# A change to a kernel

A Trainium2 kernel in raw Bass. Each change is traced through the code before it is run; then its result is given, and at the end why.

## The inputs

From the reference program:

~~~python
kernel_name = 'mk_macaron_d1_jaxref_r8_aea259'
_drawn_inputs = setup_inputs
def setup_inputs(seed: int=0):
    np.random.seed(seed)
    _w = jnp.asarray
    def _L0_attn_setup():
        import jax, jax.numpy as jnp
        import numpy as np
        NUM_HEADS = 16
        key = jax.random.key(seed)
        ks = jax.random.split(key, 11)
        B, S, D = (4, 128, 128)
        M = 128
        hd = D // NUM_HEADS
        s = 0.02
        return {'x': jax.random.normal(ks[0], (B, S, D), jnp.float32), 'Wq': jax.random.normal(ks[1], (D, D), jnp.float32) * s, 'bq': jax.random.normal(ks[2], (D,), jnp.float32) * s, 'Wk': jax.random.normal(ks[3], (D, D), jnp.float32) * s, 'bk': jax.random.normal(ks[4], (D,), jnp.float32) * s, 'Wv': jax.random.normal(ks[5], (D, D), jnp.float32) * s, 'bv': jax.random.normal(ks[6], (D,), jnp.float32) * s, 'Wo': jax.random.normal(ks[7], (D, D), jnp.float32) * s, 'bo': jax.random.normal(ks[8], (D,), jnp.float32) * s, 'rel_k': jax.random.normal(ks[9], (2 * M + 1, hd), jnp.float32), 'rel_v': jax.random.normal(ks[10], (2 * M + 1, hd), jnp.float32)}
    _L0_attn_in = _L0_attn_setup()
    def _L0_ffn_setup():
        import jax, jax.numpy as jnp
        import numpy as np
        HIDDEN = 128
        INTER = 512
        key = jax.random.key(seed)
        k1, k2, k3, k4, k5 = jax.random.split(key, 5)
        hidden_states = jax.random.normal(k1, (4, 256, HIDDEN), dtype=jnp.float32)
        W1 = jax.random.normal(k2, (HIDDEN, INTER), dtype=jnp.float32) * (1.0 / np.sqrt(HIDDEN))
        b1 = jax.random.normal(k3, (INTER,), dtype=jnp.float32) * 0.02
        W2 = jax.random.normal(k4, (INTER, HIDDEN), dtype=jnp.float32) * (1.0 / np.sqrt(INTER))
        b2 = jax.random.normal(k5, (HIDDEN,), dtype=jnp.float32) * 0.02
        return {'hidden_states': hidden_states, 'W1': W1, 'b1': b1, 'W2': W2, 'b2': b2}
    _L0_ffn_in = _L0_ffn_setup()
    _d = {'L0_attn_x': _L0_attn_in['x'], 'L0_attn_Wq': _L0_attn_in['Wq'], 'L0_attn_bq': _L0_attn_in['bq'], 'L0_attn_Wk': _L0_attn_in['Wk'], 'L0_attn_bk': _L0_attn_in['bk'], 'L0_attn_Wv': _L0_attn_in['Wv'], 'L0_attn_bv': _L0_attn_in['bv'], 'L0_attn_Wo': _L0_attn_in['Wo'], 'L0_attn_bo': _L0_attn_in['bo'], 'L0_attn_rel_k': _L0_attn_in['rel_k'], 'L0_attn_rel_v': _L0_attn_in['rel_v'], 'L0_ffn_W1': _L0_ffn_in['W1'], 'L0_ffn_b1': _L0_ffn_in['b1'], 'L0_ffn_W2': _L0_ffn_in['W2'], 'L0_ffn_b2': _L0_ffn_in['b2']}
    _x0 = _d['L0_attn_x']
    _d['L0_attn_x'] = jax.random.normal(jax.random.fold_in(jax.random.key(seed), 1), (8, 512, 128), dtype=_x0.dtype)
    del _x0
    return _d
def setup_inputs(seed=0):
    import zlib
    import numpy as np
    out = dict(_drawn_inputs(seed))
    spreads = {}
    factors = {'L0_attn_Wq': 6.465,
     'L0_attn_bq': 8.0,
     'L0_attn_Wk': 8.0,
     'L0_attn_bk': 8.0,
     'L0_attn_Wv': 7.096,
     'L0_attn_bv': 8.0,
     'L0_attn_bo': 3.181,
     'L0_attn_rel_k': 5.117,
     'L0_ffn_b1': 5.104,
     'L0_ffn_b2': 3.433}
    for name, (base, spread) in spreads.items():
        noise = np.random.default_rng([zlib.crc32(name.encode()), seed]).standard_normal(out[name].shape)
        drawn = base * np.exp(spread * noise) if base else spread * noise
        out[name] = jnp.asarray(drawn.astype(out[name].dtype))
    for name, factor in factors.items():
        out[name] = (out[name] * factor).astype(out[name].dtype)
    return out
~~~

## The kernel

This version passes the check below. Parts that the changes do not touch are left out, as marked.

~~~python
from contextlib import ExitStack
import numpy as np
import concourse.bass as bass
from concourse import mybir
F32 = mybir.dt.float32
BF16 = mybir.dt.bfloat16
ALU = mybir.AluOpType
ACT = mybir.ActivationFunctionType
AX = mybir.AxisListType
RMAX = bass.bass_isa.ReduceOp.max
P = 128
B, S, D = 8, 512, 128
H, HD = 16, 8
INTER = 512
REL = 128
NC = S // P
UQ = 32
UPG = P // UQ
UPB = S // UQ
COLS = H * UQ
EPS = 1e-5
SCALE = float(HD) ** -0.5
PAIRS = [(0, 0), (0, 1), (0, 2), (1, 0), (1, 1), (1, 2), (2, 0), (2, 1)]
NP = len(PAIRS)
Q_ROWS = [slice(0, 3), slice(3, 6), slice(6, 8)]
K_ROWS = [slice(0, 7, 3), slice(1, 8, 3), slice(2, 6, 3)]
HALF = NP * HD
TR0, TRW = 512, 1024
TV0 = 2 * P - 1
TVW = 3 * P
OCT = 8
NO = P // OCT
SUM_ROW = 3 * HD
def seat(h):
    return (h // 3, h % 3, 0) if h < 12 else (h - 12, 0, 1)
BY_QUADRANT = sorted(range(H), key=lambda h: (seat(h)[2], seat(h)[1], seat(h)[0]))
UP, DOWN = 1, 2
LAST_T = 3 * NC
KEYS, QUERIES, VALUES = LAST_T + 1, LAST_T + 2, LAST_T + 3
NSTAGE = LAST_T + 4
def by_act(k):
    return sum(1 for s in range(k + 1) if s <= LAST_T and s % 3 != DOWN or s in (KEYS, QUERIES))
ACT_STAGES = by_act(NSTAGE - 1)
def stages_at(t):
    if t % 2 == 0 and 2 <= t <= 2 * NC + 2:
        return [(3 * t // 2 - 3,), (3 * t // 2 - 2,), (3 * t // 2 - 1,)]
    return [(), (VALUES,) if t == VALUES_AT else (), ()]
NORMS = NC + 1
VALUES_AT = 2 * NC + 3
K_SLOT = 2 * NC + 3
Q_SLOT = 2 * NC + 3
QEO_SLOT = Q_SLOT + 2
V_RAW_SLOT = VALUES_AT + 1
V_SLOT = 3
TAIL = 10
def constants():
    p = np.arange(P)
    ident = np.eye(P, dtype=np.float32)
    sel = np.zeros((P, 3, 32), np.float32)
    for place in range(3):
        sel[p, place, HD * place + p % HD] = 1
    spread = np.zeros((P, 2, P), np.float32)
    for region in range(2):
        place = (p % 32) // HD if region == 0 else 0 * p
        spread[p - p % 32 + SUM_ROW + np.where(place < 3, place, 0), region, p] = 1
    own = np.zeros((P, 2, OCT), np.float32)
    own[p, p // 64, 7 - (p % 64) // 8] = 1
    part = np.zeros((P, 3), np.float32)
    part[p, [PAIRS[r % NP][1] for r in p]] = 1
    return np.ascontiguousarray(np.concatenate(
        [ident, spread.reshape(P, -1), sel.reshape(P, -1), own.reshape(P, -1), part], axis=1))
CW = constants().shape[1]
ZEROED = 7
def build(nc, x, wqT, wkT, wvT, woT, bq, bk, bv, bo, relkT, relv, w1, b1, w2, b2, cst, out):
    with ExitStack() as ctx:
        def sb(name, shape, dt=F32):
            return ctx.enter_context(nc.sbuf_tensor(name, shape, dt))
        def ps(name, shape):
            return ctx.enter_context(nc.psum_tensor(name, shape, F32))
        def sem(name):
            return ctx.enter_context(nc.semaphore(name))
        stack_k = nc.dram_tensor("stack_k", (2, H, HD, NP, S), BF16).ap()
        stack_q = nc.dram_tensor("stack_q", (2, H, HD, NP, S), BF16).ap()
        stack_qe = nc.dram_tensor("stack_qe", (2, H, HD, NP, S), BF16).ap()
        stack_qo = nc.dram_tensor("stack_qo", (2, H, HD, NP, S), BF16).ap()
        relv_ext = nc.dram_tensor("relv_ext", (2 * TV0 + 1, HD), F32).ap()
        w1_sb = sb("w1_sb", [P, INTER])
        w2_sb = sb("w2_sb", [P, NC, D])
        wq_sb, wk_sb, wv_sb = (sb(n, [P, D]) for n in ("wq_sb", "wk_sb", "wv_sb"))
        wo_sb = sb("wo_sb", [P, 2, D])
        b1_sb = sb("b1_sb", [P, NC])
        bq_sb, bk_sb = sb("bq_sb", [P, 1]), sb("bk_sb", [P, 1])
        bv_sb, bo_sb, b2_sb = sb("bv_sb", [P, D]), sb("bo_sb", [P, D]), sb("b2_sb", [P, D])
        b2_half = sb("b2_half", [P, D])
        relv_far = sb("relv_far", [P, 2, HD])
        cst_sb = sb("cst_sb", [P, CW])
        ident = cst_sb[:, 0:P]
        spread = cst_sb[:, P:3 * P].rearrange("p (a b) -> p a b", a=2)
        sel = cst_sb[:, 3 * P:3 * P + 96].rearrange("p (a b) -> p a b", a=3)
        own = cst_sb[:, 3 * P + 96:3 * P + 96 + 2 * OCT].rearrange("p (a b) -> p a b", a=2)
        part = cst_sb[:, 3 * P + 96 + 2 * OCT:CW]
        tr = sb("tr", [P, TRW], BF16)
        tv = sb("tv", [P, TVW * HD])
        x_in = sb("x_in", [P, NC, D])
# ... lines 105 to 119 left out
        qf, kf = sb("qf", [P, S]), sb("kf", [P, S])
        qp, kp = sb("qp", [P, 3, S], BF16), sb("kp", [P, 3, S], BF16)
# ... lines 122 to 129 left out
        mtmp = sb("mtmp", [P, 2, H, UQ])
        mx = [sb(f"mx{i}", [P, COLS]) for i in range(2)]
        mall = [sb(f"mall{i}", [P, COLS]) for i in range(2)]
        rown = sb("rown", [P, H, P])
        trf = rown[:, 0:TRW // P, :].rearrange("p a b -> p (a b)")
        trr = rown[:, TRW // P:2 * TRW // P, :].rearrange("p a b -> p (a b)")
        trp = mtmp[:, 0].rearrange("p h q -> p (h q)").bitcast(BF16)
        o_sb, rden, attT = (sb(n, [P, 2, P]) for n in ("o_sb", "rden", "attT"))
        ps_s = ps("ps_s", [P, NC * COLS])
        ps_r = ps("ps_r", [P, 512])
        ps_o = ps("ps_o", [P, 512])
        ps_a = ps("ps_a", [P, 512])
        ps_b = ps("ps_b", [P, 512])
        c_loaded = sem("c_loaded")
# ... lines 144 to 155 left out
        q_split, k_split = sem("q_split"), sem("k_split")
# ... lines 157 to 159 left out
        k_stored, q_stored = sem("k_stored"), sem("q_stored")
# ... lines 161 to 166 left out
        shifted = sem("shifted")
        exped = sem("exped")
        v_used = sem("v_used")
        rel_done = sem("rel_done")
        masked = sem("masked")
        o_done = sem("o_done")
        o_copied, spread_done = sem("o_copied"), sem("spread_done")
        wo_zeroed, ones_set = sem("wo_zeroed"), sem("ones_set")
        rden_made, att_made = sem("rden_made"), sem("att_made")
        post_mm = sem("post_mm")
        x2_made = sem("x2_made")
        xn3T_made, h3_made = sem("xn3T_made"), sem("h3_made")
        xf_made, fin_made = sem("xf_made"), sem("fin_made")
# ... lines 180 to 182 left out
        out_t = out.rearrange("b (t p) d -> b t p d", p=P)
        loads = [
            (w1_sb[:], w1), (w2_sb[:], w2.rearrange("(c p) d -> p c d", p=P)),
            (wq_sb[:], wqT), (wk_sb[:], wkT), (wv_sb[:], wvT),
            (b1_sb[:], b1), (bq_sb[:], bq), (bk_sb[:], bk),
            (bv_sb[:], bv), (bo_sb[:], bo), (b2_sb[:], b2), (cst_sb[:], cst),
        ]
        NEARW = 2 * REL + 1
# ... lines 191 to 193 left out
                loads.append((trf[HALF * n + NP * d:HALF * n + NP * (d + 1), j0:j0 + NEARW],
                              relkT[d:d + 1, :].to_broadcast([NP, NEARW])))
        far_rows = [relv[0:1, :], relv[2 * REL:2 * REL + 1, :]]
        N_LOADS = len(loads) + 3 + 8
        block = ctx.enter_context(nc.Block())
        def every_batch(e, body, tail):
            body(0, 0, True)
            with e.Fori(0, (B - 2) // 2) as n:
                body(2 * n + 1, 1, True)
                body(2 * n + 2, 0, True)
            body(B - 1, 1, False)
            tail(B - 1)
        def at_least(e, s, n):
            if not isinstance(n, int) or n > 0:
                e.wait_ge(s, n)
        def stands_alone(e):
            e.sem_inc(wait_held, 1)
        def live(G):
            return not isinstance(G, int) or 0 <= G < B * NC
        @block.sync
        def _(sp):
            sp.dma_start(x_in[:], x_t[0]).then_inc(x_loaded, 16)
            mid = TV0 - REL
            sp.dma_start(relv_ext[mid:mid + NEARW, :], relv).then_inc(ext_made, 16)
            sp.dma_start(relv_ext[0:mid, :], bass.AP(relv.tensor, 0, [[0, mid], [1, HD]])).then_inc(ext_made, 16)
            sp.dma_start(relv_ext[mid + NEARW:, :],
                         bass.AP(relv.tensor, 2 * REL * HD, [[0, mid], [1, HD]])).then_inc(ext_made, 16)
            for dst, src in loads:
                sp.dma_start(dst, src).then_inc(c_loaded, 16)
            sp.wait_ge(wo_zeroed, 1)
            for quad in range(4):
                sp.dma_start(wo_sb[32 * quad:32 * quad + SUM_ROW, 0, :],
                             woT[SUM_ROW * quad:SUM_ROW * (quad + 1), :]).then_inc(c_loaded, 16)
                sp.dma_start(wo_sb[32 * quad:32 * quad + HD, 1, :],
                             woT[4 * SUM_ROW + HD * quad:4 * SUM_ROW + HD * (quad + 1), :]).then_inc(c_loaded, 16)
            for n in range(2):
                sp.dma_start(relv_far[:, n, :],
                             bass.AP(relv.tensor, n * 2 * REL * HD, [[0, P], [1, HD]])).then_inc(c_loaded, 16)
            sp.wait_ge(ext_made, 48)
            sp.dma_start(tv[:], bass.AP(relv_ext.tensor, 0, [[HD, P], [1, TVW * HD]])).then_inc(c_loaded, 16)
            def store_stacks(b, par):
                at_least(sp, k_split, 4 * b + 4)
                for i, pairs in enumerate(K_ROWS):
                    sp.dma_start(stack_k[par].rearrange("h d c s -> (h d) c s")[:, pairs],
                                 kp[:, i:i + 1, :].to_broadcast([P, len(range(NP)[pairs]), S])).then_inc(k_stored, 16)
                at_least(sp, qeo_made, b + 1)
                for i, pairs in enumerate(Q_ROWS):
                    for dst, src in ((stack_q, qp), (stack_qe, qe), (stack_qo, qo)):
                        sp.dma_start(dst[par].rearrange("h d c s -> (h d) c s")[:, pairs],
                                     src[:, i:i + 1, :].to_broadcast([P, len(range(NP)[pairs]), S])
                                     ).then_inc(q_stored, 16)
                sp.wait_ge(k_stored, 48 * (b + 1))
                for hp in range(2):
                    sp.dma_start(k2[par][HALF * hp:HALF * hp + HALF],
                                 stack_k[par].rearrange("(a hp) d c s -> hp (d c) a s", hp=2)[hp]).then_inc(k_ready, 16)
                sp.wait_ge(q_stored, 144 * (b + 1))
            def load_queries(b, par, g):
                at_least(sp, scored, 4 * UPG * (NC * b + g - 1))
                q = slice(P * g, P * g + P)
                for hp in range(2):
                    rows = slice(HALF * hp, HALF * hp + HALF)
                    sp.dma_start(qh[rows, g % 2].rearrange("r (a hp) q -> r hp a q", hp=2)[:, hp],
                                 stack_q[par].rearrange("(a hp) d c s -> hp (d c) a s", hp=2)[hp][:, :, q]
                                 ).then_inc(q_ready[g % 2], 16)
                    sp.dma_start(qq[rows, g % 2],
                                 (stack_qe, stack_qo)[hp][par].rearrange("h d c s -> (d c) h s")[:, :, q]
                                 ).then_inc(q_ready[g % 2], 16)
            def store_out(b, back):
                G = NC * b - back
                if not live(G):
                    return
                at_least(sp, fin_made, G + 1)
                stands_alone(sp)
                bb, g = b - (back + NC - 1) // NC, (-back) % NC
                sp.dma_start(out_t[bb, g], out_sb[g % 2][:]).then_inc(out_stored[g % 2], 16)
# ... lines 269 to 272 left out
            def body(b, par, more):
                if more:
                    at_least(sp, x1_made, 2 * NC * (b + 1))
                    stands_alone(sp)
                    sp.dma_start(x_in[:], x_t[b + 1]).then_inc(x_loaded, 16)
                store_out(b, 3)
                load_queries(b, par, 2)
                store_out(b, 2)
                load_queries(b, par, 3)
                store_out(b, 1)
                if more:
                    store_stacks(b + 1, 1 - par)
                    load_queries(b + 1, 1 - par, 0)
                store_out(b, 0)
                if more:
                    load_queries(b + 1, 1 - par, 1)
            def tail(b):
                for back in (-1, -2, -3):
                    store_out(b, back)
                for i in range(2):
                    sp.wait_ge(out_stored[i], 16 * B * NC // 2)
            every_batch(sp, body, tail)
        @block.tensor
        def _(pe):
            def stage(b, k):
                n = NSTAGE * b + k
                m, part_k = divmod(k, 3)
                if k <= LAST_T and part_k == 0:
                    if m == 0:
                        at_least(pe, v_made, b)
                    else:
                        at_least(pe, xn_made[1], NC * b + m)
                    if m < NC:
                        at_least(pe, xn_made[0], NC * b + m + 1)
                else:
                    at_least(pe, pre_act, ACT_STAGES * b + by_act(k - 1))
                if k == VALUES:
                    for c in range(NC):
                        mm = pe.matmul(ps_a[:, P * c:P * c + P], xn2T[:, P * c:P * c + P], wv_sb[:],
                                       start=True, stop=True)
                elif k > LAST_T:
                    mm = pe.matmul(ps_a[:], (wk_sb if k == KEYS else wq_sb)[:], xn2T[:], start=True, stop=True)
                elif part_k == 0:
                    if m < NC:
                        mm = pe.transpose(ps_a[:, 0:P], xn1[:], ident)
                    if m > 0:
                        mm = pe.transpose(ps_a[:, P:2 * P], xn2[:], ident)
                elif part_k == UP:
                    for i in range(NC):
                        mm = pe.matmul(ps_a[:, P * i:P * i + P], w1_sb[:, P * i:P * i + P], xn1T[:],
                                       start=True, stop=True)
                else:
                    for i in range(NC):
                        mm = pe.matmul(ps_a[:, 0:D], hT[:, i, :], w2_sb[:, i, :], start=(i == 0), stop=(i == NC - 1))
                mm.then_inc(pre_mm, 1)
# ... lines 328 to 354 left out
            def values(b, g, G, half):
                if half == 0:
                    at_least(pe, exped, UPG * (G + 1))
                    at_least(pe, o_copied, G)
                if g == 0:
                    at_least(pe, v_laid, 8 * b + 4 * half + 4)
                for c in range(2 * half, 2 * half + 2):
                    v = v_far if abs(c - g) > 1 else v_pad
                    for n, h in enumerate(BY_QUADRANT):
                        quad, _, region = seat(h)
                        mm = pe.matmul(ps_o[32 * quad:32 * quad + 32, P * region:P * region + P], v[:, c, h, :],
                                       w[g % 2][:, c, h, :], start=(c == 0 and n < 4), stop=False,
                                       skip_group_check=True)
                if half == 1:
                    mm.then_inc(v_used, 1)
            def spread_sums(G):
                at_least(pe, o_copied, G + 1)
                at_least(pe, fin_made, G)
                for region in range(2):
                    mm = pe.matmul(ps_b[:, P * region:P * region + P], spread[:, region, :], o_sb[:, region, :],
                                   start=True, stop=True)
                mm.then_inc(spread_done, 1)
            def relative(g, G, half, ops=range(NO // 4)):
                at_least(pe, masked, 2 * G + half)
                at_least(pe, exped, UPG * G + 2 * (half + 1))
                for op in ops:
                    near = [c for c in range(NC) if abs(c - g) <= 1]
                    for c in near:
                        for jj in range(2):
                            oc = NO // 2 * half + 2 * op + jj
                            i0 = P * (c - g) - OCT * oc + TV0 - (OCT - 1)
                            mm = pe.matmul(ps_r[64 * jj:64 * jj + 64, P * op:P * op + P],
                                           tv[:, HD * i0:HD * (i0 + OCT)],
                                           w[g % 2][:, c, :, OCT * oc:OCT * oc + OCT],
                                           start=(c == near[0]), stop=(c == near[-1]))
                if ops[-1] == NO // 4 - 1:
                    mm.then_inc(rel_done, 1)
            def select(G):
                at_least(pe, masked, 2 * G + 2)
                for h in BY_QUADRANT:
                    quad, place, region = seat(h)
                    mm = pe.matmul(ps_o[32 * quad:32 * quad + 32, P * region:P * region + P], sel[:, place, :],
                                   rown[:, h, :], start=False, stop=(region == 1), skip_group_check=True)
                mm.then_inc(o_done, 1)
            def after(G, k):
                if k == 0:
                    at_least(pe, att_made, G + 1)
                    for region in range(2):
                        mm = pe.matmul(ps_b[:, 0:D], attT[:, region, :], wo_sb[:, region, :],
                                       start=(region == 0), stop=(region == 1))
                elif k == 1:
                    at_least(pe, xn_made[2], G + 1)
                    mm = pe.transpose(ps_b[:, 0:P], xn3[:], ident)
                elif k == 2:
                    at_least(pe, xn3T_made, G + 1)
                    for i in range(NC):
                        mm = pe.matmul(ps_b[:, P * i:P * i + P], w1_sb[:, P * i:P * i + P], xn3T[:],
                                       start=True, stop=True)
                else:
                    at_least(pe, h3_made, G + 1)
                    for i in range(NC):
                        mm = pe.matmul(ps_b[:, 0:D], h3T[:, i, :], w2_sb[:, i, :], start=(i == 0), stop=(i == NC - 1))
                mm.then_inc(post_mm, 1)
            def slot(b, par, t, more):
                g, j = divmod(t, UPG)
                G = NC * b + g
# ... lines 421 to 433 left out
                    if live(G - 2):
                        select(G - 2)
                elif j == 1:
                    if live(G - 2):
                        spread_sums(G - 2)
                    if live(G - 1):
                        relative(vg, G - 1, 0, range(2, NO // 4))
                        values(vb, vg, G - 1, 0)
                elif j == 2:
                    if live(G - 1):
                        values(vb, vg, G - 1, 1)
                    if live(G - 2):
                        after(G - 2, 0)
                else:
                    if live(G - 2):
                        after(G - 2, 1)
                    if live(G - 1):
                        relative(vg, G - 1, 1)
                    if live(G - 2):
                        after(G - 2, 2)
                for k in end:
                    stage(b + 1, k)
            pe.wait_ge(c_loaded, 16 * N_LOADS)
            for k in range(NSTAGE):
                stage(0, k)
            pe.wait_ge(tr_step, 11)
            def body(b, par, more):
                for t in range(UPB):
                    slot(b, par, t, more)
            def tail(b):
                for t in range(UPB, UPB + TAIL):
                    slot(b, 1, t, False)
            every_batch(pe, body, tail)
        @block.scalar
        def _(act):
            def stage(b, k):
                if by_act(k) == by_act(k - 1):
                    return
                at_least(act, pre_mm, NSTAGE * b + k + 1)
                m, part_k = divmod(k, 3)
                if k == KEYS:
                    at_least(act, k_split, 4 * b)
                    ins = act.activation(kf[:], ps_a[:], ACT.Identity, bias=bk_sb[:, 0:1])
                elif k == QUERIES:
                    at_least(act, q_split, 4 * b)
                    ins = act.activation(qf[:], ps_a[:], ACT.Identity, bias=bq_sb[:, 0:1])
                elif part_k == 0:
                    if m < NC:
                        ins = act.copy(xn1T[:], ps_a[:, 0:P])
                    if m > 0:
                        ins = act.copy(xn2T[:, P * (m - 1):P * m], ps_a[:, P:2 * P])
                else:
                    for i in range(NC):
                        ins = act.activation(hT[:, i, :], ps_a[:, P * i:P * i + P], ACT.Relu, bias=b1_sb[:, i:i + 1])
                ins.then_inc(pre_act, 1)
            def evacuate(b, t):
                g, j = divmod(t, UPG)
                u, G = UPB * b + t, NC * b + g
                if j == 0:
                    at_least(act, rel_done, 2 * G - 2)
                for pair in range(2):
                    at_least(act, scored, 4 * u + 2 * pair + 2)
                    dst = w[g % 2][:, 2 * pair:2 * pair + 2, :, UQ * j:UQ * j + UQ].rearrange("p c h q -> p (c h) q")
                    src = ps_s[:, 2 * COLS * pair:2 * COLS * (pair + 1)].rearrange("p (a q) -> p a q", q=UQ)
                    act.copy(dst, src).then_inc(evacuated, 1)
            def exponent(u, t):
                g, j = divmod(t % UPB, UPG)
                at_least(act, shifted, u + 1)
                v = w[g % 2][:, :, :, UQ * j:UQ * j + UQ].rearrange("p c h q -> p (c h) q")
                act.activation(v, v, ACT.Exp, scale=SCALE).then_inc(exped, 1)
            def even_odd(b):
                at_least(act, q_split, 4 * b + 4)
                at_least(act, q_stored, 144 * b)
                for i, dst in enumerate((qe, qo)):
                    ins = act.copy(dst[:].rearrange("p a (s two) -> p a s two", two=2)[:, :, :, i],
                                   qp[:].rearrange("p a (s two) -> p a s two", two=2)[:, :, :, i])
                ins.then_inc(qeo_made, 1)
            def slot(b, t, more):
                g, j = divmod(t, UPG)
                G = NC * b + g
# ... lines 514 to 541 left out
            def body(b, par, more):
                for t in range(UPB):
                    slot(b, t, more)
            def tail(b):
                for t in range(UPB, UPB + TAIL):
                    slot(b, t, False)
            every_batch(act, body, tail)
        @block.vector
        def _(dve):
            def statistics(i, n, src):
                dve.bn_stats(st[:, i, :], src).then_inc(stats[i], 1)
                at_least(dve, stats[i], 2 * n + 1)
                stands_alone(dve)
                dve.bn_aggr(mv[:, i, :], st[:, i, :]).then_inc(stats[i], 1)
            def normalise(i, src, dst):
                dve.tensor_scalar(dst, src, mv[:, i, 0:1], rstd[:, i:i + 1],
                                  ALU.subtract, ALU.mult).then_inc(xn_made[i], 1)
# ... lines 559 to 577 left out
            def norm_apply(b, par, m):
                at_least(dve, rstd_made[0], NORMS * b + m + 1)
                if m > 0:
                    normalise(1, x1[par][:, m - 1, :], xn2[:])
                if m < NC:
                    normalise(0, x_in[:, m, :], xn1[:])
            def stage(b, k):
                if k == QUERIES:
                    at_least(dve, pre_act, ACT_STAGES * b + by_act(k))
                    at_least(dve, q_stored, 144 * b)
                    dve.tensor_copy(qp[:, 0, :], qf[:]).then_inc(q_split, 1)
                    at_least(dve, q_split, 4 * b + 1)
                    dve.tensor_tensor(qf[:], qf[:], qp[:, 0, :], ALU.subtract).then_inc(q_split, 1)
                    at_least(dve, q_split, 4 * b + 2)
                    dve.tensor_copy(qp[:, 1, :], qf[:]).then_inc(q_split, 1)
                    at_least(dve, q_split, 4 * b + 3)
                    dve.tensor_tensor(qp[:, 2, :], qf[:], qp[:, 1, :], ALU.subtract).then_inc(q_split, 1)
                elif k == VALUES:
                    at_least(dve, pre_mm, NSTAGE * b + k + 1)
                    at_least(dve, v_laid, 8 * b)
                    dve.tensor_tensor(v_raw[:], ps_a[:].rearrange("p (c d) -> p c d", c=NC),
                                      bv_sb[:].unsqueeze(1).to_broadcast([P, NC, D]), ALU.add).then_inc(v_made, 1)
            def chunk_max(b, t):
                g, j = divmod(t, UPG)
                u = UPB * b + t
                at_least(dve, evacuated, 2 * u + 2)
                v = w[g % 2][:, :, :, UQ * j:UQ * j + UQ]
                at_least(dve, maxed, u)
                dve.tensor_tensor(mtmp[:].rearrange("p c h q -> p (c h) q"),
                                  v[:, 0:2].rearrange("p c h q -> p (c h) q"),
                                  v[:, 2:4].rearrange("p c h q -> p (c h) q"), ALU.max).then_inc(mtmp_made, 1)
                at_least(dve, mtmp_made, u + 1)
                dve.tensor_tensor(mx[t % 2][:], mtmp[:, 0].rearrange("p h q -> p (h q)"),
                                  mtmp[:, 1].rearrange("p h q -> p (h q)"), ALU.max).then_inc(maxed, 1)
            def shift(u, t):
                g, j = divmod(t % UPB, UPG)
                at_least(dve, max_known, u + 1)
                v = w[g % 2][:, :, :, UQ * j:UQ * j + UQ]
                m = mall[t % 2][:].rearrange("p (h q) -> p h q", h=H).unsqueeze(1).to_broadcast([P, NC, H, UQ])
                dve.tensor_tensor(v, v, m, ALU.subtract).then_inc(shifted, 1)
            def mask(G, half):
                at_least(dve, rel_done, 2 * G + half + 1)
                if half == 0:
                    at_least(dve, o_done, G)
                r = ps_r[:].rearrange("p (o h q) -> p h o q", h=H, q=OCT)
                for jj in range(2):
                    dst = rown[:, :, 64 * half:64 * half + 64].rearrange("p h (o j q) -> p h o j q", j=2, q=OCT)[:, :, :, jj]
                    m = own[:, jj, :].unsqueeze(1).unsqueeze(1).to_broadcast([P, H, 4, OCT])
                    ins = dve.tensor_tensor(dst, r, m, ALU.mult)
                ins.then_inc(masked, 1)
            def attention(G):
                at_least(dve, spread_done, G + 1)
                dve.reciprocal(rden[:].rearrange("p r q -> p (r q)"), ps_b[:, 0:2 * P]).then_inc(rden_made, 1)
                at_least(dve, rden_made, G + 1)
                dve.tensor_tensor(attT[:], o_sb[:], rden[:], ALU.mult).then_inc(att_made, 1)
            def residual(G, g, par):
                at_least(dve, post_mm, 4 * G + 1)
                dve.tensor_tensor(xa[:], ps_b[:, 0:D], bo_sb[:], ALU.add).then_inc(x2_made, 1)
                at_least(dve, x2_made, 2 * G + 1)
                dve.tensor_tensor(x2[g % 2][:], xa[:], x1[par][:, g, :], ALU.add).then_inc(x2_made, 1)
                at_least(dve, x2_made, 2 * G + 2)
                statistics(2, G, x2[g % 2][:])
                at_least(dve, stats[2], 2 * G + 2)
                dve.tensor_scalar(var[:, 2:3], mv[:, 2, 1:2], EPS, None, ALU.add).then_inc(var_made[1], 1)
            def finish(G, g, b_last):
                at_least(dve, post_mm, 4 * G + 4)
                dve.scalar_tensor_tensor(out=xf[:], in0=ps_b[:, 0:D], scalar=0.5, in1=x2[g % 2][:],
                                         op0=ALU.mult, op1=ALU.add).then_inc(xf_made, 1)
                at_least(dve, xf_made, G + 1)
                at_least(dve, out_stored[g % 2], 16 * (2 * b_last + g // 2))
                dve.tensor_tensor(out_sb[g % 2][:], xf[:], b2_half[:], ALU.add).then_inc(fin_made, 1)
            def slot(b, par, t, more):
                g, j = divmod(t, UPG)
                G = NC * b + g
                def back(n):
                    q, place = divmod(g - n, NC)
                    return place, (par + q) % 2, b + q
# ... lines 655 to 679 left out
                    chunk_max(b, t)
                if t <= UPB and not (isinstance(b, int) and UPB * b + t == 0):
                    shift(UPB * b + t - 1, t - 1)
            dve.memset(wo_sb[:], 0.0).then_inc(wo_zeroed, 1)
            dve.memset(qe[:], 0.0).then_inc(zeroed, 1)
            dve.memset(qo[:], 0.0).then_inc(zeroed, 1)
            dve.memset(mv[:], 1.0).then_inc(zeroed, 1)
            dve.wait_ge(c_loaded, 16 * N_LOADS)
            dve.tensor_scalar(b2_half[:], b2_sb[:], 0.5, None, ALU.mult).then_inc(half_made, 1)
            dve.wait_ge(zeroed, ZEROED)
            for m in range(NORMS):
# ... lines 691 to 716 left out
            def body(b, par, more):
                for t in range(UPB):
                    slot(b, par, t, more)
            def tail(b):
                for t in range(UPB, UPB + TAIL):
                    slot(b, 1, t, False)
            every_batch(dve, body, tail)
        @block.gpsimd
        def _(pool):
            def split_keys(b, part):
                if part == 0:
                    at_least(pool, pre_act, ACT_STAGES * b + by_act(KEYS))
                    at_least(pool, k_stored, 48 * b)
                    stands_alone(pool)
                    pool.tensor_copy(kp[:, 0, :], kf[:]).then_inc(k_split, 1)
                    at_least(pool, k_split, 4 * b + 1)
                    pool.tensor_tensor(kf[:], kf[:], kp[:, 0, :], ALU.subtract).then_inc(k_split, 1)
                else:
                    at_least(pool, k_split, 4 * b + 2)
                    stands_alone(pool)
                    pool.tensor_copy(kp[:, 1, :], kf[:]).then_inc(k_split, 1)
                    at_least(pool, k_split, 4 * b + 3)
                    pool.tensor_tensor(kp[:, 2, :], kf[:], kp[:, 1, :], ALU.subtract).then_inc(k_split, 1)
            def sum_values(b, n):
                at_least(pool, v_made, b + 1)
                src = v_raw[:, 2 * n:2 * n + 2, :].rearrange("p c (h d) -> p (c h) d", d=HD)
                dst = v_sum[:, 2 * n:2 * n + 2, :].rearrange("p c (h d) -> p (c h) d", d=HD)
                far = relv_far[:, n, :].unsqueeze(1).to_broadcast([P, 2 * H, HD])
                pool.tensor_tensor(dst, src, far, ALU.add).then_inc(v_sums, 1)
            def lay_values(b, n):
                src, dst = ((v_raw, v_pad), (v_sum, v_far))[n]
                at_least(pool, v_used, NC * b)
                at_least(pool, v_sums, 2 * b + 2)
                stands_alone(pool)
                for place in range(4):
                    lo, hi, step = (place, 12, 3) if place < 3 else (12, H, 1)
                    c0 = HD * (place % 3)
                    pool.tensor_copy(
                        dst[:, :, lo:hi:step, c0:c0 + HD],
                        src[:].rearrange("p c (h d) -> p c h d", d=HD)[:, :, lo:hi:step, :]).then_inc(v_laid, 1)
            def root(i, n):
                cols = (slice(0, 2), slice(2, 3))[i]
                at_least(pool, var_made[i], n + 1)
                pool.tensor_tensor(rstd[:, cols], var[:, cols], minus_half[:, 0:2 - i], ALU.pow).then_inc(rstd_made[i], 1)
            def slot(b, t, more):
                u = UPB * b + t
                g, j = divmod(t, UPG)
                G = NC * b + g
# ... lines 765 to 797 left out
            def body(b, par, more):
                for t in range(UPB):
                    slot(b, t, more)
            def tail(b):
                for t in range(UPB, UPB + TAIL):
                    slot(b, t, False)
            every_batch(pool, body, tail)
def kernel(**inputs):
# ... lines 806 to 808 left out
    def rows(v):
        return np.broadcast_to(v, (P, v.shape[0]))
# ... lines 811 to 821 left out
    args = [nc.dram_tensor(k, v.shape, mybir.dt.from_np(v.dtype), kind="ExternalInput").ap()
            for k, v in arrays.items()]
    out = nc.dram_tensor("out", (B, S, D), F32, kind="ExternalOutput").ap()
# ... lines 825 to 828 left out
~~~

## The check

Each version is built for the chip and then run in the instruction-level simulator with its race detector on. The run must end, and the outputs must be finite and agree with the reference within bounds. A version can fail by a data race, a semaphore race, a deadlock, NaN or inf, wrong values, a read of memory that it has not written, or a refusal by the build. The simulator fills memory that was never written with NaN and refuses most reads of bytes that still belong to an earlier tile.

## Change 1, to the kernel above

~~~diff
--- before.py
+++ after.py
@@ -49,7 +49,7 @@
 VALUES_AT = 2 * NC + 3
 K_SLOT = 2 * NC + 3
 Q_SLOT = 2 * NC + 3
-QEO_SLOT = Q_SLOT + 2
+QEO_SLOT = Q_SLOT + 1
 V_RAW_SLOT = VALUES_AT + 1
 V_SLOT = 3
 TAIL = 10
@@ -60,15 +60,18 @@
     for place in range(3):
         sel[p, place, HD * place + p % HD] = 1
     spread = np.zeros((P, 2, P), np.float32)
-    for region in range(2):
-        place = (p % 32) // HD if region == 0 else 0 * p
-        spread[p - p % 32 + SUM_ROW + np.where(place < 3, place, 0), region, p] = 1
-    own = np.zeros((P, 2, OCT), np.float32)
-    own[p, p // 64, 7 - (p % 64) // 8] = 1
+    gather = np.zeros((P, 2, P), np.float32)
+    for h in range(H):
+        quad, place, region = seat(h)
+        for d in range(HD):
+            spread[32 * quad + SUM_ROW + place, region, HD * h + d] = 1
+            gather[32 * quad + HD * place + d, region, HD * h + d] = 1
+    own = np.zeros((P, OCT), np.float32)
+    own[p, 7 - (p % 64) // 8] = 1
     part = np.zeros((P, 3), np.float32)
     part[p, [PAIRS[r % NP][1] for r in p]] = 1
     return np.ascontiguousarray(np.concatenate(
-        [ident, spread.reshape(P, -1), sel.reshape(P, -1), own.reshape(P, -1), part], axis=1))
+        [ident, spread.reshape(P, -1), gather.reshape(P, -1), sel.reshape(P, -1), own, part], axis=1))
 CW = constants().shape[1]
 ZEROED = 7
 def build(nc, x, wqT, wkT, wvT, woT, bq, bk, bv, bo, relkT, relv, w1, b1, w2, b2, cst, out):
@@ -86,8 +89,7 @@
         relv_ext = nc.dram_tensor("relv_ext", (2 * TV0 + 1, HD), F32).ap()
         w1_sb = sb("w1_sb", [P, INTER])
         w2_sb = sb("w2_sb", [P, NC, D])
-        wq_sb, wk_sb, wv_sb = (sb(n, [P, D]) for n in ("wq_sb", "wk_sb", "wv_sb"))
-        wo_sb = sb("wo_sb", [P, 2, D])
+        wq_sb, wk_sb, wv_sb, wo_sb = (sb(n, [P, D]) for n in ("wq_sb", "wk_sb", "wv_sb", "wo_sb"))
         b1_sb = sb("b1_sb", [P, NC])
         bq_sb, bk_sb = sb("bq_sb", [P, 1]), sb("bk_sb", [P, 1])
         bv_sb, bo_sb, b2_sb = sb("bv_sb", [P, D]), sb("bo_sb", [P, D]), sb("b2_sb", [P, D])
@@ -96,9 +98,10 @@
         cst_sb = sb("cst_sb", [P, CW])
         ident = cst_sb[:, 0:P]
         spread = cst_sb[:, P:3 * P].rearrange("p (a b) -> p a b", a=2)
-        sel = cst_sb[:, 3 * P:3 * P + 96].rearrange("p (a b) -> p a b", a=3)
-        own = cst_sb[:, 3 * P + 96:3 * P + 96 + 2 * OCT].rearrange("p (a b) -> p a b", a=2)
-        part = cst_sb[:, 3 * P + 96 + 2 * OCT:CW]
+        gather = cst_sb[:, 3 * P:5 * P].rearrange("p (a b) -> p a b", a=2)
+        sel = cst_sb[:, 5 * P:5 * P + 96].rearrange("p (a b) -> p a b", a=3)
+        own = cst_sb[:, 5 * P + 96:5 * P + 96 + OCT]
+        part = cst_sb[:, 5 * P + 96 + OCT:CW]
         tr = sb("tr", [P, TRW], BF16)
         tv = sb("tv", [P, TVW * HD])
         x_in = sb("x_in", [P, NC, D])
@@ -130,11 +133,12 @@
         mtmp = sb("mtmp", [P, 2, H, UQ])
         mx = [sb(f"mx{i}", [P, COLS]) for i in range(2)]
         mall = [sb(f"mall{i}", [P, COLS]) for i in range(2)]
-        rown = sb("rown", [P, H, P])
-        trf = rown[:, 0:TRW // P, :].rearrange("p a b -> p (a b)")
-        trr = rown[:, TRW // P:2 * TRW // P, :].rearrange("p a b -> p (a b)")
-        trp = mtmp[:, 0].rearrange("p h q -> p (h q)").bitcast(BF16)
-        o_sb, rden, attT = (sb(n, [P, 2, P]) for n in ("o_sb", "rden", "attT"))
+        rown = sb("rown", [P, H, NO // 2, OCT])
+        trf = w[1][:, 0, 0:H // 2, :].rearrange("p a b -> p (a b)")
+        trr = w[1][:, 0, H // 2:H, :].rearrange("p a b -> p (a b)")
+        trp = w[1][:, 1, 0:H // 4, :].rearrange("p a b -> p (a b)").bitcast(BF16)
+        o_sb = sb("o_sb", [P, 2, P])
+        rden, attT = sb("rden", [P, P]), sb("attT", [P, P])
         ps_s = ps("ps_s", [P, NC * COLS])
         ps_r = ps("ps_r", [P, 512])
         ps_o = ps("ps_o", [P, 512])
@@ -170,8 +174,8 @@
         rel_done = sem("rel_done")
         masked = sem("masked")
         o_done = sem("o_done")
-        o_copied, spread_done = sem("o_copied"), sem("spread_done")
-        wo_zeroed, ones_set = sem("wo_zeroed"), sem("ones_set")
+        o_copied, compacted = sem("o_copied"), sem("compacted")
+        ones_set = sem("ones_set")
         rden_made, att_made = sem("rden_made"), sem("att_made")
         post_mm = sem("post_mm")
         x2_made = sem("x2_made")
@@ -183,7 +187,7 @@
         out_t = out.rearrange("b (t p) d -> b t p d", p=P)
         loads = [
             (w1_sb[:], w1), (w2_sb[:], w2.rearrange("(c p) d -> p c d", p=P)),
-            (wq_sb[:], wqT), (wk_sb[:], wkT), (wv_sb[:], wvT),
+            (wq_sb[:], wqT), (wk_sb[:], wkT), (wv_sb[:], wvT), (wo_sb[:], woT),
             (b1_sb[:], b1), (bq_sb[:], bq), (bk_sb[:], bk),
             (bv_sb[:], bv), (bo_sb[:], bo), (b2_sb[:], b2), (cst_sb[:], cst),
         ]
@@ -194,7 +198,7 @@
                 loads.append((trf[HALF * n + NP * d:HALF * n + NP * (d + 1), j0:j0 + NEARW],
                               relkT[d:d + 1, :].to_broadcast([NP, NEARW])))
         far_rows = [relv[0:1, :], relv[2 * REL:2 * REL + 1, :]]
-        N_LOADS = len(loads) + 3 + 8
+        N_LOADS = len(loads) + 3
         block = ctx.enter_context(nc.Block())
         def every_batch(e, body, tail):
             body(0, 0, True)
@@ -220,19 +224,13 @@
                          bass.AP(relv.tensor, 2 * REL * HD, [[0, mid], [1, HD]])).then_inc(ext_made, 16)
             for dst, src in loads:
                 sp.dma_start(dst, src).then_inc(c_loaded, 16)
-            sp.wait_ge(wo_zeroed, 1)
-            for quad in range(4):
-                sp.dma_start(wo_sb[32 * quad:32 * quad + SUM_ROW, 0, :],
-                             woT[SUM_ROW * quad:SUM_ROW * (quad + 1), :]).then_inc(c_loaded, 16)
-                sp.dma_start(wo_sb[32 * quad:32 * quad + HD, 1, :],
-                             woT[4 * SUM_ROW + HD * quad:4 * SUM_ROW + HD * (quad + 1), :]).then_inc(c_loaded, 16)
             for n in range(2):
                 sp.dma_start(relv_far[:, n, :],
                              bass.AP(relv.tensor, n * 2 * REL * HD, [[0, P], [1, HD]])).then_inc(c_loaded, 16)
             sp.wait_ge(ext_made, 48)
             sp.dma_start(tv[:], bass.AP(relv_ext.tensor, 0, [[HD, P], [1, TVW * HD]])).then_inc(c_loaded, 16)
             def store_stacks(b, par):
-                at_least(sp, k_split, 4 * b + 4)
+                at_least(sp, k_split, 3 * b + 3)
                 for i, pairs in enumerate(K_ROWS):
                     sp.dma_start(stack_k[par].rearrange("h d c s -> (h d) c s")[:, pairs],
                                  kp[:, i:i + 1, :].to_broadcast([P, len(range(NP)[pairs]), S])).then_inc(k_stored, 16)
@@ -367,13 +365,14 @@
                                        skip_group_check=True)
                 if half == 1:
                     mm.then_inc(v_used, 1)
-            def spread_sums(G):
+            def compact(G):
                 at_least(pe, o_copied, G + 1)
-                at_least(pe, fin_made, G)
-                for region in range(2):
-                    mm = pe.matmul(ps_b[:, P * region:P * region + P], spread[:, region, :], o_sb[:, region, :],
-                                   start=True, stop=True)
-                mm.then_inc(spread_done, 1)
+                at_least(pe, xf_made, G)
+                for n, rows in enumerate((spread, gather)):
+                    for region in range(2):
+                        mm = pe.matmul(ps_b[:, P * n:P * n + P], rows[:, region, :], o_sb[:, region, :],
+                                       start=(region == 0), stop=(region == 1))
+                mm.then_inc(compacted, 1)
             def relative(g, G, half, ops=range(NO // 4)):
                 at_least(pe, masked, 2 * G + half)
                 at_least(pe, exped, UPG * G + 2 * (half + 1))
@@ -391,17 +390,20 @@
                     mm.then_inc(rel_done, 1)
             def select(G):
                 at_least(pe, masked, 2 * G + 2)
-                for h in BY_QUADRANT:
-                    quad, place, region = seat(h)
-                    mm = pe.matmul(ps_o[32 * quad:32 * quad + 32, P * region:P * region + P], sel[:, place, :],
-                                   rown[:, h, :], start=False, stop=(region == 1), skip_group_check=True)
+                stands_alone(pe)
+                for jj in range(2):
+                    rows = slice(64 * jj, 64 * jj + 64)
+                    for h in BY_QUADRANT:
+                        quad, place, region = seat(h)
+                        cols = ps_o[32 * quad:32 * quad + 32, P * region:P * region + P]
+                        mm = pe.matmul(cols.rearrange("r (o j q) -> r j o q", j=2, q=OCT)[:, jj],
+                                       sel[rows, place, :], rown[rows, h], start=False,
+                                       stop=(region == 1), skip_group_check=True)
                 mm.then_inc(o_done, 1)
             def after(G, k):
                 if k == 0:
                     at_least(pe, att_made, G + 1)
-                    for region in range(2):
-                        mm = pe.matmul(ps_b[:, 0:D], attT[:, region, :], wo_sb[:, region, :],
-                                       start=(region == 0), stop=(region == 1))
+                    mm = pe.matmul(ps_b[:, 0:D], attT[:], wo_sb[:], start=True, stop=True)
                 elif k == 1:
                     at_least(pe, xn_made[2], G + 1)
                     mm = pe.transpose(ps_b[:, 0:P], xn3[:], ident)
@@ -434,10 +436,11 @@
                     if live(G - 2):
                         select(G - 2)
                 elif j == 1:
-                    if live(G - 2):
-                        spread_sums(G - 2)
                     if live(G - 1):
                         relative(vg, G - 1, 0, range(2, NO // 4))
+                    if live(G - 2):
+                        compact(G - 2)
+                    if live(G - 1):
                         values(vb, vg, G - 1, 0)
                 elif j == 2:
                     if live(G - 1):
@@ -445,10 +448,12 @@
                     if live(G - 2):
                         after(G - 2, 0)
                 else:
+                    if live(G - 1):
+                        relative(vg, G - 1, 1, range(0, 2))
                     if live(G - 2):
                         after(G - 2, 1)
                     if live(G - 1):
-                        relative(vg, G - 1, 1)
+                        relative(vg, G - 1, 1, range(2, NO // 4))
                     if live(G - 2):
                         after(G - 2, 2)
                 for k in end:
@@ -472,11 +477,15 @@
                 at_least(act, pre_mm, NSTAGE * b + k + 1)
                 m, part_k = divmod(k, 3)
                 if k == KEYS:
-                    at_least(act, k_split, 4 * b)
-                    ins = act.activation(kf[:], ps_a[:], ACT.Identity, bias=bk_sb[:, 0:1])
+                    at_least(act, k_split, 3 * b)
+                    at_least(act, k_stored, 48 * b)
+                    act.activation(kf[:], ps_a[:], ACT.Identity, bias=bk_sb[:, 0:1])
+                    ins = act.activation(kp[:, 0, :], ps_a[:], ACT.Identity, bias=bk_sb[:, 0:1])
                 elif k == QUERIES:
-                    at_least(act, q_split, 4 * b)
-                    ins = act.activation(qf[:], ps_a[:], ACT.Identity, bias=bq_sb[:, 0:1])
+                    at_least(act, q_split, 3 * b)
+                    at_least(act, q_stored, 144 * b)
+                    act.activation(qf[:], ps_a[:], ACT.Identity, bias=bq_sb[:, 0:1])
+                    ins = act.activation(qp[:, 0, :], ps_a[:], ACT.Identity, bias=bq_sb[:, 0:1])
                 elif part_k == 0:
                     if m < NC:
                         ins = act.copy(xn1T[:], ps_a[:, 0:P])
@@ -502,7 +511,7 @@
                 v = w[g % 2][:, :, :, UQ * j:UQ * j + UQ].rearrange("p c h q -> p (c h) q")
                 act.activation(v, v, ACT.Exp, scale=SCALE).then_inc(exped, 1)
             def even_odd(b):
-                at_least(act, q_split, 4 * b + 4)
+                at_least(act, q_split, 3 * b + 3)
                 at_least(act, q_stored, 144 * b)
                 for i, dst in enumerate((qe, qo)):
                     ins = act.copy(dst[:].rearrange("p a (s two) -> p a s two", two=2)[:, :, :, i],
@@ -584,13 +593,10 @@
             def stage(b, k):
                 if k == QUERIES:
                     at_least(dve, pre_act, ACT_STAGES * b + by_act(k))
-                    at_least(dve, q_stored, 144 * b)
-                    dve.tensor_copy(qp[:, 0, :], qf[:]).then_inc(q_split, 1)
-                    at_least(dve, q_split, 4 * b + 1)
                     dve.tensor_tensor(qf[:], qf[:], qp[:, 0, :], ALU.subtract).then_inc(q_split, 1)
-                    at_least(dve, q_split, 4 * b + 2)
+                    at_least(dve, q_split, 3 * b + 1)
                     dve.tensor_copy(qp[:, 1, :], qf[:]).then_inc(q_split, 1)
-                    at_least(dve, q_split, 4 * b + 3)
+                    at_least(dve, q_split, 3 * b + 2)
                     dve.tensor_tensor(qp[:, 2, :], qf[:], qp[:, 1, :], ALU.subtract).then_inc(q_split, 1)
                 elif k == VALUES:
                     at_least(dve, pre_mm, NSTAGE * b + k + 1)
@@ -620,16 +626,14 @@
                 if half == 0:
                     at_least(dve, o_done, G)
                 r = ps_r[:].rearrange("p (o h q) -> p h o q", h=H, q=OCT)
-                for jj in range(2):
-                    dst = rown[:, :, 64 * half:64 * half + 64].rearrange("p h (o j q) -> p h o j q", j=2, q=OCT)[:, :, :, jj]
-                    m = own[:, jj, :].unsqueeze(1).unsqueeze(1).to_broadcast([P, H, 4, OCT])
-                    ins = dve.tensor_tensor(dst, r, m, ALU.mult)
-                ins.then_inc(masked, 1)
+                dve.tensor_tensor(rown[:, :, 4 * half:4 * half + 4, :], r,
+                                  own.unsqueeze(1).unsqueeze(1).to_broadcast([P, H, 4, OCT]),
+                                  ALU.mult).then_inc(masked, 1)
             def attention(G):
-                at_least(dve, spread_done, G + 1)
-                dve.reciprocal(rden[:].rearrange("p r q -> p (r q)"), ps_b[:, 0:2 * P]).then_inc(rden_made, 1)
+                at_least(dve, compacted, G + 1)
+                dve.reciprocal(rden[:], ps_b[:, 0:P]).then_inc(rden_made, 1)
                 at_least(dve, rden_made, G + 1)
-                dve.tensor_tensor(attT[:], o_sb[:], rden[:], ALU.mult).then_inc(att_made, 1)
+                dve.tensor_tensor(attT[:], ps_b[:, P:2 * P], rden[:], ALU.mult).then_inc(att_made, 1)
             def residual(G, g, par):
                 at_least(dve, post_mm, 4 * G + 1)
                 dve.tensor_tensor(xa[:], ps_b[:, 0:D], bo_sb[:], ALU.add).then_inc(x2_made, 1)
@@ -680,7 +684,6 @@
                     chunk_max(b, t)
                 if t <= UPB and not (isinstance(b, int) and UPB * b + t == 0):
                     shift(UPB * b + t - 1, t - 1)
-            dve.memset(wo_sb[:], 0.0).then_inc(wo_zeroed, 1)
             dve.memset(qe[:], 0.0).then_inc(zeroed, 1)
             dve.memset(qo[:], 0.0).then_inc(zeroed, 1)
             dve.memset(mv[:], 1.0).then_inc(zeroed, 1)
@@ -726,16 +729,12 @@
             def split_keys(b, part):
                 if part == 0:
                     at_least(pool, pre_act, ACT_STAGES * b + by_act(KEYS))
-                    at_least(pool, k_stored, 48 * b)
-                    stands_alone(pool)
-                    pool.tensor_copy(kp[:, 0, :], kf[:]).then_inc(k_split, 1)
-                    at_least(pool, k_split, 4 * b + 1)
                     pool.tensor_tensor(kf[:], kf[:], kp[:, 0, :], ALU.subtract).then_inc(k_split, 1)
-                else:
-                    at_least(pool, k_split, 4 * b + 2)
+                    at_least(pool, k_split, 3 * b + 1)
                     stands_alone(pool)
                     pool.tensor_copy(kp[:, 1, :], kf[:]).then_inc(k_split, 1)
-                    at_least(pool, k_split, 4 * b + 3)
+                else:
+                    at_least(pool, k_split, 3 * b + 2)
                     pool.tensor_tensor(kp[:, 2, :], kf[:], kp[:, 1, :], ALU.subtract).then_inc(k_split, 1)
             def sum_values(b, n):
                 at_least(pool, v_made, b + 1)
~~~

### Trace

1. Hunks in order.
 - `QEO_SLOT` goes from 13 to 12.
 - `constants()`: new `spread`, new `gather`, `own` becomes [P, 8].
 - `wo_sb` becomes [P, D], loaded whole in `loads`; its memset, `wo_zeroed` and 8 DMAs go.
 - Constant column slices move.
 - `rown` halves to [P, H, 8, 8]; `trf`, `trr`, `trp` move into `w[1]`; `rden`, `attT` become [P, P].
 - `spread_done` is replaced by `compacted`; `N_LOADS` loses its `+ 8` term.
 - `k_split`, `q_split` count 3 per batch instead of 4.
 - `compact` writes `ps_b`; `select` uses two 64-row halves into `ps_o`; `after(G, 0)` is one matmul.
 - PE slot order at j = 1 and j = 3 changes.
 - ACT writes `kf`/`kp[:, 0]` and `qf`/`qp[:, 0]`; DVE and Pool lose that copy.
 - `mask` is one multiply; `attention` reads `ps_b` twice.

2. Constants. The columns are ident 128, spread 256, gather 256, sel 96, own 8, part 3. The slices P:3P, 3P:5P, 5P:5P+96, then 8, then the rest match. `spread` and `gather` each fill column 8h+d for all 16 heads, so all 128 output columns have one source row. No denominator is left at zero by an empty column.

3. `wo_sb`. The old placement put woT rows 24*quad + 8*place + d at seat (quad, place, 0), that is, row 8h + d with h = 3*quad + place. Region 1 took 96 + 8*quad, h = 12 + quad. The new `attT` row order is 8h + d, so the plain `woT` matches. `N_LOADS` = len(loads) + 3 counts two `relv_far` and one `tv`; the wo load is in `loads`.

4. Aliases on `w[1]`. `trf` is 8 x 128 = 1024 columns, `trr` the other 8 heads, `trp` 4 x 128 = 512 words bitcast to 1024 bf16; all equal TRW if `w` is fp32, and its declaration is left out. Could a score land there early? The first write into `w[1]` seen is `evacuate` at t = 4, behind `scored`, which PE issues after `pe.wait_ge(tr_step, 11)`. The table builders themselves are left out; on the printed lines the reuse starts after them.

5. Keys. ACT for batch b waits `k_split` 3b, `k_stored` 48b, writes `kf`, then `kp[:, 0]`, and increments `pre_act` on the second. Is the first write covered? The Trainium skill states ScalarE's queue is strict FIFO (PSUM page), and the increment comes with the later instruction. Pool then waits `pre_act`. Increments for b = 0: subtract gives 1, copy after wait 1 gives 2, last subtract after wait 2 gives 3. `store_stacks(0)` waits 3; b = 1 starts at 3, waits 4 and 5, ends at 6; b = 7 ends at 24. Overwriting `kp[:, 1]` and `[:, 2]` needs the earlier DMA reads finished; ACT's `k_stored` wait precedes `pre_act`, so Pool inherits it.

6. Queries. Same shape: ACT waits `q_split` 3b and `q_stored` 144b; DVE subtracts, waits 3b+1, 3b+2; `even_odd` waits 3b+3. Could ACT's new `q_stored` wait block for ever? Batch b's QUERIES stage is issued in body b-1 at t = 10, while SP stored batch b-1 in body b-2 or the prologue, without needing this stage. `even_odd` at slot 12 instead of 13 needs DVE's split. The placing in `slot` is left out; `Q_SLOT` is 11, one slot earlier, so nothing printed makes a cycle. bf16 rounding of the affine result plus a residual from the fp32 copy gives the same split.

7. `mask`. Row p of `ps_r` belongs to jj = p // 64, so compacting to `rown[p, h, 4*half + o, q]` loses nothing: the old destination for the other jj was a zero. Shapes are [P, 16, 4, 8] on destination, `r` and the broadcast `own`. Half 0 waits `o_done` G, so the previous `select` has read `rown`.

8. `select`. For jj, rows 64*jj.., moving [64, 8, 8], output [32, 8, 8] with o stepping 16 and j fixed: column 16o + 8jj + q, which matches the old order. `sel[p, place, 8*place + p % 8]` works on either half. Accumulation: `values` wrote every column of both regions in each quadrant with M = 32, so the has_written bits are set and `start=False` adds.

9. Do the two halves collide in PSUM? Rows 0-63 and 64-127 are different row tiles into the `ps_o` bank. The skill's PSUM page warns that different row tiles must not access one bank at the same time. Between jj = 0 and jj = 1 the order is quads 0,1,2,3 (heads 12 to 15), then quads 0,1,2,3 (heads 0 to 3), with no wait between them. The same quadrant recurs after four matmuls, with other quadrants between. The TensorE page says matmuls complete in program order, but that does not separate overlapping streams. On the chip this stays open. The check is the simulator, and no printed line shows whether it models overlap within the one PE queue. `stands_alone(pe)` before the loop separates nothing inside it.

10. `compact`. It waits `o_copied` G+1 and `xf_made` G. Is `xf_made` enough in place of `fin_made`? The only read of `ps_b` in `finish` is the instruction that increments `xf_made`; the later add reads `xf`. Columns 0:128 hold sums, 128:256 numerators; the second group's start clears bits of a completed group only, data stays. DVE waits `compacted`, then reads `ps_b` as one PSUM input with `rden` in SBUF, legal. `after(G, 0)` overwrites `ps_b` only after `att_made`, when both reads are done. `o_sb` is no longer read by DVE; its next overwrite follows `o_done` of the next group, and PE issues that `select` after this `compact` and after `after(G, 0)`.

11. NaN through the all-row contraction: `o_sb` rows come from `ps_o` quadrants fully written by 32-wide matmuls. `spread` contracted all 128 rows of `o_sb` too, so spare rows are no new source.

12. PE order. At j = 1 `relative(.., 0, range(2, 4))` precedes `compact`: it needs `masked` 2(G-1) and `exped`, neither of which needs `compact(G-2)`. At j = 3 `relative(.., 1, range(0, 2))` waits `masked` 2(G-1)+1, which DVE gives after `rel_done` from j = 1 and `o_done` from j = 0. Could DVE sit behind `after(G-2, 1)`? `residual` needs only `after(G-2, 0)`, at j = 2; the `xn3` transpose feeds an ACT copy, and the `exped` asked for was already required by `values` at j = 1. `rel_done` fires only when `ops[-1]` is 3: once per half.

13. Weighing. Counts, layouts and PSUM reuse agree, and no cycle appears. The riskiest new access is `select`'s two row tiles into `ps_o`; ordering it rests on the single PE queue and on four quadrants between repeats, not on a semaphore. The aliases in `w[1]` close on `pe.wait_ge(tr_step, 11)`. The forecast is a pass, with a PSUM bank conflict as the chief alternative.

Verdict before the run: it passes the check (chance of passing: 73 in 100).

### Result

The version failed with a data race.

~~~text
PsumBankConflict: PSUM bank conflict (core 0): PE WRITE(ps_o) and the earlier PE WRITE(ps_o) both use PSUM bank 5, partitions 0-31, and nothing orders them: the earlier instruction is PE instruction #871 and engine PE is only synchronized with PE instructions through #761. PSUM collision: two Tensor Engine matmuls from different row tiles (stationary operands at SBUF partitions 0 and 64, tiling mode 64x32) write the same PSUM bank quadrant (partitions 0-31 and 0-31) without ordering. The PE array runs different row tiles of one tiling mode concurrently; on trn2 this is NRT error 1004 (PSUM_COLLISION) at 4 or more fp32 columns per matmul and silently wrong sums at 1-2 columns.
Prior Instruction I-1355 :  PE Matmult out=[dt.float32@ps_o_set+128:[[512, 32], [16, 8], [1, 8]]] in=[dt.float32@rown_set+768:[[1024, 64], [1, 64]], dt.float32@cst_sb_set+640:[[747, 64], [1, 32]]] start_tensor_calc=False stop_tensor_calc=True tile_size=(64, 32) tile_position=(0, 0) 
Current Instruction I-1359 :  PE Matmult out=[dt.float32@ps_o_set+8:[[512, 32], [16, 8], [1, 8]]] in=[dt.float32@rown_set+65536:[[1024, 64], [1, 64]], dt.float32@cst_sb_set+48448:[[747, 64], [1, 32]]] start_tensor_calc=False stop_tensor_calc=False tile_size=(64, 32) tile_position=(64, 0) 
~~~

## Trying a fix

Step 9 found it: `select` #871, head 12 at `ps_o`+128, and head 0 at +8 use row tiles 0 and 64 in bank 5, partitions 0-31; synchronization reaches only #761. A counted PE wait between the `jj` halves can order them; no other printed matmul contracts over split rows.

~~~diff
--- before.py
+++ after.py
@@ -175,4 +175,5 @@
         masked = sem("masked")
         o_done = sem("o_done")
+        half_selected = sem("half_selected")
         o_copied, compacted = sem("o_copied"), sem("compacted")
         ones_set = sem("ones_set")
@@ -393,4 +394,8 @@
                 stands_alone(pe)
                 for jj in range(2):
+                    if jj == 1:
+                        mm.then_inc(half_selected, 1)
+                        at_least(pe, half_selected, G + 1)
+                        stands_alone(pe)
                     rows = slice(64 * jj, 64 * jj + 64)
                     for h in BY_QUADRANT:
~~~

The last upper-half matmul raises `half_selected` to G + 1, and PE waits for that before row tile 64 starts. Completion in program order covers the other fifteen. The producer precedes the wait, so no cycle arises, and the new semaphore replaces the removed `wo_zeroed` in number. The remaining risk is a hidden fault after the first `select`, such as in `compact` or the left-out slot order; that weighs less than the direct cure. Chance of passing: 83 in 100.

The patched version passed the check.

The run confirms that a completion wait between the two halves passes the simulator check; the patched version was not run on a chip. It cures the fault: matmuls from the row tile at 64 no longer write the `ps_o` bank while those from the row tile at 0 in the same `select` may be in flight. It gives up overlap between the halves in `select`, and the change otherwise stands. No other printed matmul contracts over split rows.

## Why change 1 failed

Two TensorE matmuls from different row tiles of one tiling mode need to be ordered by completion when they write the same PSUM bank and quadrant, even at disjoint columns. The Trainium skill's PSUM page reports that a chip is harmed too: error 1004 at four or more columns, silently wrong sums at one or two. The old `select` contracted all 128 rows, one row tile, so queue order was enough.

The trace in hindsight. Step 9 found the place, gave the warning that different row tiles must not access one bank at the same time, and saw "no wait between them". It then left the hazard open as a matter of what the simulator models. Two things were at hand: the check runs with the race detector on and fails a version for a data race, and the PSUM page reports a measured 1004 for this kind of pair. Completion in program order and a distance of four matmuls between repeats are not ordering between row tiles.

Step 9 also names the wrong heads at the boundary, though its order of quadrants is right. `BY_QUADRANT` sorts by region, then place, then quadrant, so heads 0, 3, 6, 9 come first and 12 to 15 last. Its "(heads 0 to 3)" should read 0, 3, 6, 9.

Step 13 leaned on queue order and found that PSUM reuse agrees, which the message refutes. Its "four quadrants between repeats" is one too many, since three other quadrants lie between.

To carry over. When matmuls from different row tiles of one tiling mode write the same PSUM bank and quadrant, as when a change splits the contraction rows into halves, look for something that orders the later write after the completion of the earlier one; order on the TensorE queue does not serve across row tiles.
